# A change to a kernel

A Trainium2 kernel in raw Bass. Each change is traced through the code before it is run; then its result is given, and at the end why.

## The inputs

From the reference program:

~~~python
kernel_name = 'mk_gnn_ffn_d1_gnn_r32_7e50d7'
~~~

The reference program's inputs, by name, type and shape:

~~~text
x: float32 [3125, 256]
src: int32 [50000]
dst: int32 [50000]
L0_gnn_conv_weight: float32 [256, 256]
L0_gnn_conv_bias: float32 [256]
L0_gnn_self_weight: float32 [256, 256]
L0_gnn_bias: float32 [256]
L0_gnn_gamma: float32 [256]
L0_gnn_beta: float32 [256]
L0_ffn_gate_w: float32 [256, 8]
L0_ffn_gate_b: float32 [8]
L0_ffn_w1: float32 [8, 256, 1024]
L0_ffn_b1: float32 [8, 1024]
L0_ffn_w2: float32 [8, 1024, 256]
L0_ffn_b2: float32 [8, 256]
~~~

## The kernel

This version passes the check below. Parts that the changes do not touch are left out, as marked.

~~~python
from contextlib import ExitStack
from math import ceil
import concourse.bass as bass
from concourse import mybir
ALU = mybir.AluOpType
ACT = mybir.ActivationFunctionType
AX_X = mybir.AxisListType.X
F32 = mybir.dt.float32
F32R = mybir.dt.float32r
BF16 = mybir.dt.bfloat16
I32 = mybir.dt.int32
NT = 25
MARGIN = 4
BATCH = 8
CG = 4
DPG = 4
DB = 2
TB = 3
XG = 5
EPS = 1e-5
ROUND = 12582912.0
NOWHERE = 1.0e6
FLT_MAX = 3.4028234663852886e38
CAPACITY_FACTOR = 1.25
INFINITE = 1.0e4
LG = 4
T_BANKS = (5, 6, 7)
COUNTS = {14: 0, 20: 1}
EXPS = {15: 0, 21: 1}
E_BANKS = (4, 1)
L_BANKS = (2, 3, 2)
def gnn_then_moe(nc, x, src, dst, conv_w, conv_b, self_w, self_b, gamma, beta,
                 gate_w, gate_b, w1, b1, w2, b2, out):
    N, D = x.shape
    E = src.shape[0]
    NX, _, F = w1.shape
    NP = N // NT
    NCH = E // NP
    CPT = NCH // NT
    WIN = CPT + 2 * MARGIN
    RING = 2 * CPT
    NB = WIN // BATCH
    KD = D // 128
    KF = F // 128
    CAP = max(1, ceil(CAPACITY_FACTOR * N / NX))
    SLOTS = 512
    SP4 = ceil(CAP / 4)
    SC = 4 * SP4
    TOK, PRB, RES = D, D + 1, D + 4
    ROW = RES + D
    GRP = 100
    NG = NCH // GRP
    HALVES = ((0, KD * F), (KD * F, KD * F + KF * D))
    BN_POOL = (1, 2, 3)
    ROUTES = ((0, 2 * LG), (2 * LG, 4 * LG), (4 * LG, NT))
    NQ = ceil(NT / LG)
    TX = NT // XG
    DC = NCH // (CG * DPG)
    NDEG = CG * DPG
    def owner(t):
        if t // TX == XG - 1:
            return "dve"
        return "pool" if t // TX >= 1 and t % TX >= 2 else "act"
    def h2_count(who, tiles):
        return sum(owner(t) == who for t in range(tiles))
    assert NT * NP == N and NCH * NP == E and CPT * NT == NCH and SC <= SLOTS
    assert WIN % BATCH == 0 and MARGIN * 2 == BATCH and NT % 2 == 1 and NX % 2 == 0
    table = nc.dram_tensor("message_table", (N, D), F32).ap()
    slots = nc.dram_tensor("dispatched_rows", (NX * SLOTS, ROW), F32).ap()
    with ExitStack() as ctx:
        def sb(name, shape, dt=F32):
            return ctx.enter_context(nc.sbuf_tensor(name, shape, dt))
        def sem(name):
            return ctx.enter_context(nc.semaphore(name))
        FB = 4
# ... lines 76 to 81 left out
            def __init__(self, start, size):
                self.at, self.end = arena_at + start, arena_at + start + size
            def place(self, name, shape, dt=F32):
                size = 2 if dt == BF16 else 4
                for n in shape[1:]:
                    size *= n
                t = nc.alloc_sbuf_tensor_at(name, shape, dt, offset=self.at)
                self.at += ceil(size / 32) * 32
                assert self.at <= self.end, name
                return t
        starts = [0, part_a, part_a + part_b, part_a + part_b + part_c, part_a + part_b + part_c + part_d,
                  part_a + part_b + part_c + part_d + part_e]
        def part(n):
            return Part(starts[n], (part_a, part_b, part_c, part_d, part_e, part_f)[n])
        XY = part(0).place("XY", [NP, NT, ROW])
        Y = XY[:, :, 0:D]
        X = XY[:, :, RES:ROW]
        Z = part(1).place("Z", [NP, NT, D])
        G = part(2).place("G", [NP, RING, D])
        OH = part(3).place("OH", [NP, WIN, NP])
# ... lines 102 to 105 left out
        wcs = p.place("wcs", [128, KD, 2 * D])
        lanes = p.place("lanes", [NP, NP, DC], BF16)
        erow = p.place("erow", [GRP, 2, NG, NP], I32)
        erow_f = p.place("erow_f", [GRP, 2, NG, NP])
        h5 = p.place("h5", [NP, TX, D])
# ... lines 111 to 125 left out
        R = p.place("R", [SP4, 2, 4, D])
# ... lines 127 to 135 left out
        def w1_of(a):
            return a[:, 0:KD * F].rearrange("p (k f) -> p k f", k=KD)
        def w2_of(a):
            return a[:, KD * F:].rearrange("p (k d) -> p k d", k=KF)
        empty = sb("empty", [SP4, 1, ROW])
        ident = sb("ident", [128, 128])
# ... lines 142 to 152 left out
        b1r = sb("b1r", [NX * KF, 128])
        b1c = sb("b1c", [128, NX * KF])
        dstT = sb("dstT", [NP, NCH])
        srcT = sb("srcT", [NP, NCH], I32)
# ... lines 157 to 170 left out
        sqdeg = sb("sqdeg", [NT, NP])
        dinv = sb("dinv", [NP, NT])
        hT = sb("hT", [128, TB, KD, NP])
        dev = sb("dev", [NP, 2, 2, D])
        fx_idx = sb("fx_idx", [NP, 1], I32)
# ... lines 176 to 181 left out
        v25 = sb("v25", [NP, 5, NT])
        slot_i = sb("slot_i", [NP, NT], I32)
        tok_i = sb("tok_i", [SP4, 2, 4], I32)
        PS = ctx.enter_context(nc.psum_tensor("PS", [128, 8, 512], F32))
        dst_ld, src_ld = sem("dst_ld"), sem("src_ld")
        z_biased, own_added = sem("z_biased"), sem("own_added")
        x_ld = [sem(f"x_ld{g}") for g in range(XG)]
        wcs_ld, rows_ld, gate_ld, b1_ld, b2_ld = (sem(s) for s in ("wcs_ld", "rows_ld", "gate_ld", "b1_ld", "b2_ld"))
        consts, ident_ready, lanes_ready = sem("consts"), sem("ident_ready"), sem("lanes_ready")
        passed = sem("passed")
        pool_step = sem("pool_step")
        dve_step = sem("dve_step")
        act_step = sem("act_step")
        erow_conv = sem("erow_conv")
        erow_turned = sem("erow_turned")
        src_ready = sem("src_ready")
        b1_turned, b1_ready = sem("b1_turned"), sem("b1_ready")
        empties_stored = sem("empties_stored")
        var_ready, std_ready, rstd_ready = sem("var_ready"), sem("std_ready"), sem("rstd_ready")
        h_ready, xh_ready, h_turned, hT_ready, xw_done, xw_copied = (
            sem(s) for s in ("h_ready", "xh_ready", "h_turned", "hT_ready", "xw_done", "xw_copied"))
        onehot_deg, deg_counted, degsqrt, degsqrt_turned, dinv_ready = (
            sem(s) for s in ("onehot_deg", "deg_counted", "degsqrt", "degsqrt_turned", "dinv_ready"))
        y_scaled = [sem(f"y_scaled{g}") for g in range(CG)]
        table_stored = sem("table_stored")
        idx_staged = sem("idx_staged")
        gathered = [sem(f"gathered{s}") for s in range(RING)]
        missed, missed_sum, flag_ready = sem("missed"), sem("missed_sum"), sem("flag_ready")
        dloc_ready, onehots, batch_done, z_done = (
            sem(s) for s in ("dloc_ready", "onehots", "batch_done", "z_done"))
        fx_staged, fx_gathered, fx_onehot, fx_mm, fx_added = (
            sem(s) for s in ("fx_staged", "fx_gathered", "fx_onehot", "fx_mm", "fx_added"))
        fx_located, fx_dev, fx_squared, fx_summed = (
            sem(s) for s in ("fx_located", "fx_dev", "fx_squared", "fx_summed"))
        tile_summed, shift_ready, dev_ready, squared, dev_summed, bn_scale, bnstd, bn_rows, bn_part, x2_ready = (
            sem(s) for s in ("tile_summed", "shift_ready", "dev_ready", "squared", "dev_summed", "bn_scale", "bnstd",
                             "bn_rows", "bn_part", "x2_ready"))
        out_init = sem("out_init")
        var2_ready, std2_ready, nmr_ready, h2_turned, h2T_ready = (
            sem(s) for s in ("var2_ready", "std2_ready", "nmr_ready", "h2_turned", "h2T_ready"))
        h2_ready = {who: sem(f"h2_ready_{who}") for who in ("act", "pool", "dve")}
        logits_done, logits_copied, logits_turned = (
            sem(s) for s in ("logits_done", "logits_copied", "logits_turned"))
        shifted, exped, picked, counted, slots_ready, probs_ready, scattered = (
            sem(s) for s in ("shifted", "exped", "picked", "counted", "slots_ready", "probs_ready", "scattered"))
        raw_ld = [sem(f"raw_ld{half}") for half in range(2)]
        w_hi_ready, w_lo_ready = sem("w_hi_ready"), sem("w_lo_ready")
        r_ld = [sem(f"r_ld{b}") for b in range(2)]
        tail_ld = [sem(f"tail_ld{b}") for b in range(2)]
        r_turned, buf_hi_ready, buf_lo_ready, hid_done, hid_relu, hid_hi_ready, hid_lo_ready = (
            sem(s) for s in ("r_turned", "buf_hi_ready", "buf_lo_ready", "hid_done", "hid_relu", "hid_hi_ready",
                             "hid_lo_ready"))
        ffn_done, y_copied, y_ready, yb_free = (sem(s) for s in ("ffn_done", "y_copied", "y_ready", "yb_free"))
        placed = [sem(f"placed{b}") for b in range(2)]
        NCONST = 10
        block = ctx.enter_context(nc.Block())
        def one(n):
            return bass.ds(n, 1)
        def hold(eng, s, n):
            eng.wait_ge(s, n)
            eng.sem_inc(passed, 1)
        def past(n):
            return n + 1
        def free(g, k):
            return TX * g + max(0, k - 1)
        @block.sync
        def _(sp):
            def edge_list(a):
                return a.rearrange("(k p j) -> p k j", k=NG, j=NP)
            sp.dma_start(erow[:, 0], edge_list(dst)).then_inc(dst_ld, 16)
            xt = x.rearrange("(t p) d -> p t d", p=NP)
            for g in range(XG):
                sp.dma_start(X[:, g * TX:(g + 1) * TX, :], xt[:, g * TX:(g + 1) * TX, :]).then_inc(x_ld[g], 16)
                if g == 0:
                    sp.dma_start(erow[:, 1], edge_list(src)).then_inc(src_ld, 16)
            def weights(e, first=False):
                sources = (w1[one(e)].rearrange("a (k p) f -> p (a k) f", p=128),
                           w2[one(e)].rearrange("a (k p) d -> p (a k) d", p=128))
                for half, (place, source) in enumerate(zip((w1_of(raw), w2_of(raw)), sources)):
                    if not first:
                        sp.wait_ge(w_hi_ready, 2 * e - 1 + half)
                        sp.wait_ge(w_lo_ready, 2 * e - 1 + half)
                    sp.dma_start(place, source).then_inc(raw_ld[half], 16)
            def load_rows(e, b):
                sp.dma_start(R[:, b], slots[bass.ds(e * SLOTS, SC), 0:D]
                             .rearrange("(p j) c -> p j c", j=4)).then_inc(r_ld[b], 16)
            def load_tail(e, b):
                sp.dma_start(tail[:, b], slots[bass.ds(e * SLOTS, SC), D:ROW]
                             .rearrange("(p j) c -> p j c", j=4)).then_inc(tail_ld[b], 16)
# ... lines 271 to 285 left out
            for g in range(XG):
                sp.wait_ge(x2_ready, g + 1)
                sp.dma_start(ot[:, g * TX:(g + 1) * TX, :], X[:, g * TX:(g + 1) * TX, :]).then_inc(out_init, 16)
            sp.wait_ge(scattered, 16 * NT)
# ... lines 290 to 295 left out
            def inputs(e, b):
                sp.wait_ge(r_turned, e - 1)
                load_rows(e, b)
                weights(e)
            def tokens(e, i, b):
                sp.wait_ge(y_ready, e - 1)
                load_tail(e, b)
                sp.wait_ge(placed[b], 64 * i)
                sp.sem_inc(yb_free, 1)
# ... lines 305 to 316 left out
        def _(pool):
            pool.memset(ident[:], 0.0).then_inc(pool_step, 1)
            pool.memset(upper[:], 1.0).then_inc(pool_step, 1)
            pool.memset(ones[:], 1.0).then_inc(consts, 1)
# ... lines 321 to 346 left out
            pool.memset(empty[:, :, TOK], NOWHERE).then_inc(consts, 1)
            pool.wait_ge(dinv_ready, 1)
            pool.wait_ge(xw_copied, past(CG * TX))
            a, z = (CG - 1) * TX, CG * TX
            pool.tensor_tensor(Y[:, a:z, :], Y[:, a:z, :],
                               dinv[:, a:z].unsqueeze(2).to_broadcast([NP, TX, D]), ALU.mult).then_inc(y_scaled[CG - 1], 1)
            pool.wait_ge(table_stored, 16 * XG)
            def gather_half(half, i):
# ... lines 355 to 384 left out
            with pool.If(late > 0):
                with pool.Fori(0, NCH) as c:
                    hold(pool, fx_staged, c + 1)
                    pool.indirect_dma_start(
                        out=G[:, 0, :], out_offset=None, in_=table,
                        in_offset=bass.IndirectOffsetOnAxis(ap=fx_idx[:, 0:1], axis=0)).then_inc(fx_gathered, 16)
            pool.wait_ge(bn_rows, 1)
            for n, g in enumerate(BN_POOL):
                piece = Z[:, g * TX:(g + 1) * TX, :]
# ... lines 394 to 396 left out
                pool.tensor_tensor(piece, piece, bnr[:, 3].unsqueeze(1).to_broadcast([NP, TX, D]),
                                   ALU.add).then_inc(bn_part, 1)
            for t in range(NT):
                if owner(t) == "pool":
# ... lines 401 to 418 left out
            def low_parts(e, b):
                for half, (a, z) in enumerate(HALVES):
                    hold(pool, w_hi_ready, 2 * e + half + 1)
                    pool.tensor_tensor(w_lo[b][:, a:z], raw[:, a:z], w_hi[b][:, a:z].bitcast(F32),
                                       ALU.subtract).then_inc(w_lo_ready, 1)
            def place_rows(e, b):
                hold(pool, y_ready, e + 1)
                for j in range(4):
                    pool.indirect_dma_start(
                        out=out, out_offset=bass.IndirectOffsetOnAxis(ap=tok_i[:, b, j:j + 1], axis=0),
                        in_=yb[:, b, j, :], in_offset=None,
                        bounds_check=N - 1, oob_is_err=False).then_inc(placed[b], 16)
# ... lines 431 to 436 left out
            place_rows(NX - 1, 1)
        @block.scalar
        def _(act):
            for k in range(KD):
                act.dma_start(wcs[:, k, 0:D], conv_w[k * 128:(k + 1) * 128, :]).then_inc(wcs_ld, 16)
                act.dma_start(wcs[:, k, D:2 * D], self_w[k * 128:(k + 1) * 128, :]).then_inc(wcs_ld, 16)
            for c, v in enumerate((conv_b, self_b, gamma, beta)):
                act.dma_start(rows[:, c], v.rearrange("(a d) -> a d", a=1).to_broadcast([NP, D])).then_inc(rows_ld, 16)
            act.dma_start(wg[:], gate_w.rearrange("(k p) e -> p k e", p=128)).then_inc(gate_ld, 16)
            act.dma_start(gb[:], gate_b.rearrange("(e a) -> e a", a=1)).then_inc(gate_ld, 16)
            act.dma_start(b1r[:], b1.rearrange("e (f p) -> (e f) p", p=128)).then_inc(b1_ld, 16)
            for s in (hT_ready, xw_copied):
                act.sem_inc(s, 1)
            act.wait_ge(consts, NCONST)
            for g in range(XG):
                act.wait_ge(var_ready, g + 1)
                act.activation(std[:, g * TX:(g + 1) * TX], mv[:, g * TX:(g + 1) * TX, 1], ACT.Sqrt,
                               bias=eps[0:NP, 0:1]).then_inc(std_ready, 1)
            def copy_hT(g, k):
                act.wait_ge(h_turned, past(TX * g + k + 1))
                act.wait_ge(xw_done, past(free(g, k)))
                act.activation(hT[:, k % 2], PS[:, 3 + k % 2, 0:KD * NP].rearrange("p (k n) -> p k n", k=KD),
                               ACT.Copy).then_inc(hT_ready, 1)
            def copy_xw(g, k, scaled):
                t = one(TX * g + k)
                act.wait_ge(xw_done, past(TX * g + k + 1))
                act.activation(Y[:, t, :].rearrange("p a d -> p (a d)"), PS[0:NP, 5 + k % 2, 0:D], ACT.Copy,
                               scale=dinv[:, t] if scaled else 1.0).then_inc(xw_copied, 1)
            def first_lap(g, scaled):
                copy_hT(g, 0)
                for k in range(1, TX):
                    copy_hT(g, k)
                    copy_xw(g, k - 1, scaled)
                copy_xw(g, TX - 1, scaled)
            with act.Fori(0, CG) as g:
                first_lap(g, False)
            act.wait_ge(erow_turned, 2)
            act.activation(srcT[:], PS[0:NP, 1, 0:NCH], ACT.Copy).then_inc(src_ready, 1)
            act.wait_ge(src_ready, 1)
            def stage(i, half, first=False):
                if not first:
                    for s in range(half * CPT, (half + 1) * CPT):
                        act.wait_ge(gathered[s], 16 * i)
                act.activation(idx[:, half * CPT:(half + 1) * CPT],
                               srcT[:, bass.ds(RING * i + half * CPT, CPT)], ACT.Copy).then_inc(idx_staged, 1)
            stage(0, 0, True)
            stage(0, 1, True)
            act.wait_ge(deg_counted, DB + NDEG)
            act.activation(sqdeg[:], PS[0:NT, 2, 0:NP], ACT.Sqrt).then_inc(degsqrt, 1)
            act.wait_ge(dinv_ready, 1)
            for g in range(CG, XG):
                first_lap(g, True)
            def layernorm(g, first, k):
                act.wait_ge(h_turned, past(TX * (g - 1) + k + 1))
                t = one(first + k)
                act.activation(h5[:, k], X[:, t, :].rearrange("p a d -> p (a d)"), ACT.Identity, bias=nmr[:, t],
                               scale=rstd[:, t]).then_inc(h_ready, 1)
            act.wait_ge(nmr_ready, 1)
            for k in range(TX):
                layernorm(XG, 0, k)
            act.wait_ge(b1_turned, 1)
            act.activation(b1c[:], PS[:, 7, 0:NX * KF], ACT.Copy).then_inc(b1_ready, 1)
            def copy_self(g, first, k):
                act.wait_ge(xw_done, past(TX * g + k + 1))
                act.activation(Z[:, one(first + k), :].rearrange("p a d -> p (a d)"), PS[0:NP, 5 + k % 2, 0:D],
                               ACT.Copy).then_inc(xw_copied, 1)
            def second_lap(g, first, last=False):
                for k in range(TX):
                    copy_hT(g, k)
                    if k >= 1:
                        copy_self(g, first, k - 1)
                    if not last:
                        layernorm(g + 1, first + TX, k)
                copy_self(g, first, TX - 1)
            with act.Fori(XG, 2 * XG - 1) as g:
                second_lap(g, TX * (g - XG))
            second_lap(2 * XG - 1, NT - TX, last=True)
            def high_parts(e, b):
                for half, (a, z) in enumerate(HALVES):
                    act.wait_ge(raw_ld[half], 16 * (e + 1))
                    act.activation(w_hi[b][:, a:z], raw[:, a:z], ACT.Copy).then_inc(w_hi_ready, 1)
            def square(t, b, done):
                act.wait_ge(dev_ready, t + 1)
                act.activation(dev[:, b, 1], dev[:, b, 0], ACT.Square).then_inc(done, 1)
            def two_squares(i):
                stage(i, 0)
                square(2 * i - 2, 0, squared)
                stage(i, 1)
                square(2 * i - 1, 1, squared)
# ... lines 526 to 536 left out
            with act.If(late > 0):
                with act.Fori(0, NT) as t:
                    act.wait_ge(fx_dev, t + 1)
                    act.activation(dev[:, 0, 1], dev[:, 0, 0], ACT.Square).then_inc(fx_squared, 1)
            act.wait_ge(bn_scale, 1)
            act.activation(bnr[:, 1], bnr[:, 0], ACT.Sqrt, bias=eps[0:NP, 0:1]).then_inc(bnstd, 1)
            act.wait_ge(gate_ld, 32)
            def copy_h2T(t):
                act.wait_ge(h2_turned, t + 1)
                if t >= TB:
                    act.wait_ge(logits_done, t - TB + 1)
                act.activation(hT[:, t % TB], PS[:, T_BANKS[t % TB], 0:KD * NP].rearrange("p (k n) -> p k n", k=KD),
                               ACT.Copy).then_inc(h2T_ready, 1)
            def copy_logits(q):
                n = min(LG, NT - LG * q)
                act.wait_ge(logits_done, LG * q + n)
                if q >= 2:
                    act.wait_ge(logits_turned, q - 1)
                act.activation(lgT[:, q % 2, 0:n * NP], PS[0:NX, E_BANKS[q % 2], 0:n * NP], ACT.Identity,
                               bias=gb[:]).then_inc(logits_copied, 1)
            def exp_part(n):
                t0, t1 = ROUTES[n]
                act.wait_ge(shifted, n + 1)
                act.activation(t8b[:, t0:t1], t8a[:, t0:t1], ACT.Exp).then_inc(exped, 1)
            def copy_tile(t):
                copy_h2T(t)
                if t % LG == AFTER - 1 and t >= LG:
                    copy_logits(t // LG - 1)
                if t in EXPS:
                    exp_part(EXPS[t])
            AFTER = 2
# ... lines 568 to 584 left out
            exp_part(len(ROUTES) - 1)
            act.wait_ge(b1_ready, 1)
            def high_rows(e):
                act.wait_ge(r_turned, e + 1)
                act.activation(buf_hi[:], PS[:, 0:KD, 0:SC], ACT.Copy).then_inc(buf_hi_ready, 1)
            def hidden(e):
                for f in range(KF):
                    act.wait_ge(hid_done, KF * e + f + 1)
                    act.wait_ge(hid_lo_ready, past(KF * e + f - 1) if f >= 2 else past(KF * e))
                    act.activation(hid[:, f % 2], PS[:, 2 + f % 2, 0:SC], ACT.Relu,
                                   bias=b1c[:, one(KF * e + f)]).then_inc(hid_relu, 1)
                    act.wait_ge(hid_relu, KF * e + f + 1)
                    act.wait_ge(ffn_done, past(e))
                    act.activation(hid_hi[:, f], hid[:, f % 2], ACT.Copy).then_inc(hid_hi_ready, 1)
            high_rows(0)
            act.wait_ge(scattered, 16 * NT)
            act.wait_ge(out_init, 16 * XG)
            hidden(0)
            high_parts(1, 1)
            high_rows(1)
            with act.Fori(1, NX // 2) as i:
                for b in range(2):
                    hidden(2 * i - 1 + b)
                    high_rows(2 * i + b)
                    high_parts(2 * i + b, b)
            hidden(NX - 1)
        @block.tensor
        def _(pe):
            for s in (h_turned, xw_done, ffn_done):
                pe.sem_inc(s, 1)
            pe.sem_inc(deg_counted, DB)
            pe.wait_ge(ident_ready, 1)
            idn = ident[0:NP, 0:NP]
            def turn_edges(which):
                pe.wait_ge(erow_conv, which + 1)
                for k in range(NG):
                    mm = pe.transpose(PS[0:NP, which, k * GRP:(k + 1) * GRP], erow_f[:, which, k],
                                      ident[0:GRP, 0:GRP])
                mm.then_inc(erow_turned, 1)
            turn_edges(0)
            def turn_h(g, k):
                pe.wait_ge(h_ready, TX * g + k + 1)
                pe.wait_ge(hT_ready, past(free(g, k)))
                for c in range(KD):
                    mm = pe.transpose(PS[:, 3 + k % 2, c * NP:(c + 1) * NP], h5[:, k, c * 128:(c + 1) * 128], idn)
                mm.then_inc(h_turned, 1)
            def times_w(g, k, which):
                pe.wait_ge(hT_ready, past(TX * g + k + 1))
                pe.wait_ge(xw_copied, past(free(g, k)))
                for c in range(KD):
                    mm = pe.matmul(PS[0:NP, 5 + k % 2, 0:D], hT[:, k % 2, c], wcs[:, c, which * D:(which + 1) * D],
                                   start=(c == 0), stop=(c == KD - 1))
                mm.then_inc(xw_done, 1)
            def count(g, b):
                pe.wait_ge(onehot_deg, DPG * g + b + 1)
                for k in range(DC):
                    mm = pe.matmul(PS[0:NT, 2, 0:NP], onq[:, b % DB, :, k], onr[:, b % DB, :, k],
                                   start=False, stop=False, skip_group_check=True)
                mm.then_inc(deg_counted, 1)
            pe.wait_ge(consts, NCONST)
            pe.matmul(PS[0:NT, 2, 0:NP], ones[0:1, 0:NT], ones[0:1, :], start=True, stop=False, skip_group_check=True)
            turn_edges(1)
            pe.wait_ge(wcs_ld, 16 * 2 * KD)
            def products(g, which, counting=False):
                turn_h(g, 0)
                for k in range(TX):
                    if k + 1 < TX:
                        turn_h(g, k + 1)
                    times_w(g, k, which)
                    if counting and k >= TX - DPG:
                        count(g, k - (TX - DPG))
            with pe.Fori(0, CG) as g:
                products(g, 0, counting=True)
            pe.wait_ge(degsqrt, 1)
            pe.transpose(PS[0:NP, 0, 0:NT], sqdeg[:], ident[0:NT, 0:NT]).then_inc(degsqrt_turned, 1)
            for g in range(CG, XG):
                products(g, 0)
            pe.wait_ge(b1_ld, 16)
            pe.transpose(PS[:, 7, 0:NX * KF], b1r[:], ident[0:NX * KF, 0:NX * KF]).then_inc(b1_turned, 1)
            with pe.Fori(XG, 2 * XG) as g:
                products(g, 1)
            pe.wait_ge(b1_ready, 1)
            pe.wait_ge(dinv_ready, 1)
            def aggregate(t, par, start, skip, end, wraps):
                for b in range(NB):
                    pe.wait_ge(onehots, NB * t + b + 1)
                    for k in range(b * BATCH, (b + 1) * BATCH):
                        if k < skip or k >= end:
                            continue
                        c = start + k
                        pe.wait_ge(gathered[c % RING], 16 * (wraps + c // RING + 1))
                        if k == skip:
                            if not isinstance(t, int) or t >= 2:
                                pe.wait_ge(z_done, t - 1)
                        mm = pe.matmul(PS[0:NP, par, 0:D], OH[:, k], G[:, c % RING, :],
                                       start=(k == skip), stop=(k == end - 1))
                    mm.then_inc(batch_done, 1)
            def sum_dev(t, b, ready, stop=False):
                pe.wait_ge(ready, t + 1)
                for c in range(2):
                    mm = pe.matmul(PS[0:NP, 2 + c, 0:D], ones[:], dev[:, b, c], start=False, stop=stop,
                                   skip_group_check=True)
                return mm
            def zero_sums():
                for c in range(2):
                    pe.matmul(PS[0:NP, 2 + c, 0:D], nought[:], rows[:, 0], start=True, stop=False,
                              skip_group_check=True)
# ... lines 692 to 694 left out
            pe.wait_ge(z_done, 1)
            pe.matmul(PS[0:NP, 7, 0:D], ones[:], Z[:, 0, :], start=True, stop=True).then_inc(tile_summed, 1)
            zero_sums()
            def two_tiles(i):
                aggregate(2 * i, 0, -MARGIN, 0, WIN, i)
                sum_dev(2 * i - 2, 0, squared).then_inc(dev_summed, 1)
                aggregate(2 * i + 1, 1, half, 0, WIN, i)
                sum_dev(2 * i - 1, 1, squared).then_inc(dev_summed, 1)
            two_tiles(1)
            pe.wait_ge(missed, 1)
# ... lines 705 to 707 left out
            aggregate(NT - 1, 0, -MARGIN, 0, CPT + MARGIN, NT // 2)
            sum_dev(NT - 3, 0, squared).then_inc(dev_summed, 1)
            sum_dev(NT - 2, 1, squared).then_inc(dev_summed, 1)
            sum_dev(NT - 1, 0, squared, stop=True).then_inc(dev_summed, 1)
            pe.wait_ge(flag_ready, 1)
            late = pe.value_load(flag[0:1, 0:1], min_val=0, max_val=E)
# ... lines 714 to 723 left out
            def turn_h2(t):
                pe.wait_ge(h2_ready[owner(t)], h2_count(owner(t), t + 1))
                if t >= TB:
                    pe.wait_ge(h2T_ready, t - TB + 1)
                for k in range(KD):
                    mm = pe.transpose(PS[:, T_BANKS[t % TB], k * NP:(k + 1) * NP], Y[:, t, k * 128:(k + 1) * 128], idn)
                mm.then_inc(h2_turned, 1)
            def logits(t):
                q, n = t // LG, t % LG
                pe.wait_ge(h2T_ready, t + 1)
                if n == 0 and q >= 2:
                    pe.wait_ge(logits_copied, q - 1)
                for k in range(KD):
                    mm = pe.matmul(PS[0:NX, E_BANKS[q % 2], n * NP:(n + 1) * NP], wg[:, k], hT[:, t % TB, k],
                                   start=(k == 0), stop=(k == KD - 1))
                mm.then_inc(logits_done, 1)
            def turn_logits(q):
                pe.wait_ge(logits_copied, q + 1)
                for t in range(LG * q, min(NT, LG * (q + 1))):
                    bank = next(b for b, (_, t1) in zip(L_BANKS, ROUTES) if t < t1)
                    mm = pe.transpose(PS[0:NP, bank, t * NX:(t + 1) * NX],
                                      lgT[:, q % 2, (t % LG) * NP:(t % LG + 1) * NP], ident[0:NX, 0:NX])
                mm.then_inc(logits_turned, 1)
            def count_tokens(n):
                t0, t1 = ROUTES[n]
                pe.wait_ge(picked, n + 1)
                counts = PS[0:NP, 0, 0:NT * NX].rearrange("p (t e) -> p t e", e=NX)
                pe.matmul(counts[:, t0:t1], upper[:], pick[:, t0:t1], start=True, stop=False, skip_group_check=True)
                for t in range(t1 - 1):
                    a = max(t + 1, t0)
                    mm = pe.matmul(counts[:, a:t1], ones_bf[:], pick[:, t].unsqueeze(1).to_broadcast([NP, t1 - a, NX]),
                                   start=False, stop=(t == t1 - 2), skip_group_check=True)
                mm.then_inc(counted, 1)
            for t in range(NT):
                turn_h2(t)
# ... lines 759 to 770 left out
            def turn_rows(e, i, b):
                pe.wait_ge(r_ld[b], 16 * (i + 1))
                for j in range(4):
                    for k in range(KD):
                        mm = pe.transpose(PS[:, k, j * SP4:(j + 1) * SP4], R[:, b, j, k * 128:(k + 1) * 128],
                                          ident[0:SP4, 0:SP4])
                mm.then_inc(r_turned, 1)
            def hidden(e, b):
                pe.wait_ge(buf_hi_ready, e + 1)
# ... lines 780 to 783 left out
                for f in range(KF):
                    cols = slice(f * 128, (f + 1) * 128)
                    if f >= 2:
                        pe.wait_ge(hid_relu, KF * e + f - 1)
                    for k in range(KD):
                        pe.matmul(PS[:, 2 + f % 2, 0:SC], h[:, k, cols], buf_hi[:, k], start=(k == 0), stop=False)
                        pe.matmul(PS[:, 2 + f % 2, 0:SC], h[:, k, cols], buf_lo[:, k], start=False, stop=False)
                        mm = pe.matmul(PS[:, 2 + f % 2, 0:SC], l[:, k, cols], buf_hi[:, k],
                                       start=False, stop=(k == KD - 1))
                    mm.then_inc(hid_done, 1)
            def results(e, b):
                pe.wait_ge(w_hi_ready, 2 * e + 2)
# ... lines 796 to 798 left out
                for f in range(KF):
                    pe.wait_ge(hid_lo_ready, past(KF * e + f + 1))
                    for j in range(4):
                        cols = slice(j * SP4, (j + 1) * SP4)
# ... lines 803 to 805 left out
                        mm = pe.matmul(o, hid_lo[:, f, cols], h[:, f], start=False, stop=(f == KF - 1))
                mm.then_inc(ffn_done, 1)
            turn_rows(0, 0, 0)
            hidden(0, 0)
# ... lines 810 to 818 left out
            hidden(NX - 1, 1)
            results(NX - 1, 1)
        @block.vector
        def _(dve):
            done = [0]
            def link(ins):
                done[0] += 1
                ins.then_inc(dve_step, 1)
                dve.wait_ge(dve_step, done[0])
            def flat(a):
                return a.rearrange("p a d -> p (a d)")
            for s in (y_copied, hid_lo_ready):
                dve.sem_inc(s, 1)
            dve.sem_inc(yb_free, 2)
            dve.wait_ge(dst_ld, 16)
            dve.tensor_copy(erow_f[:, 0], erow[:, 0]).then_inc(erow_conv, 1)
            def layer_stats(g, ready):
                for t in range(g * TX, (g + 1) * TX):
                    ins = dve.bn_stats(stats[:, t], X[:, t, :])
                link(ins)
                for t in range(g * TX, (g + 1) * TX):
                    ins = dve.bn_aggr(mv[:, t], stats[:, t])
                ins.then_inc(ready, 1)
            def layer_rstd(g, root):
                dve.wait_ge(root, g + 1)
                return dve.reciprocal(rstd[:, g * TX:(g + 1) * TX], std[:, g * TX:(g + 1) * TX])
            for g in range(XG):
                dve.wait_ge(x_ld[g], 16)
                layer_stats(g, var_ready)
                if g == 0:
                    dve.wait_ge(erow_turned, 1)
                    link(dve.tensor_copy(dstT[:], PS[0:NP, 0, 0:NCH]))
                    link(dve.tensor_scalar(qf[:], dstT[:], 1.0 / NP, 0.5 / NP - 0.5, ALU.mult, ALU.add))
                    link(dve.tensor_scalar(rf[:], qf[:], ROUND, None, ALU.add))
# ... lines 853 to 856 left out
                if g == 1:
                    dve.wait_ge(src_ld, 16)
                    dve.tensor_copy(erow_f[:, 1], erow[:, 1]).then_inc(erow_conv, 1)
                if g >= 1:
                    layer_rstd(g - 1, std_ready).then_inc(rstd_ready, TX)
# ... lines 862 to 866 left out
            dve.tensor_scalar(rstd1[:], rstd[:], 1.0, None, ALU.add).then_inc(nmr_ready, 1)
            def layernorm(g, first):
                dve.wait_ge(h_turned, past(TX * g))
                for k in range(TX):
                    dve.tensor_scalar(h5[:, k], flat(X[:, one(first + k), :]), mv[:, one(first + k), 0],
                                      rstd[:, one(first + k)], ALU.subtract, ALU.mult).then_inc(h_ready, 1)
            with dve.Fori(0, CG) as g:
                layernorm(g, TX * g)
                for b in range(DPG):
                    dve.wait_ge(deg_counted, DPG * g + b + 1)
                    c = bass.ds(DC * (DPG * g + b), DC)
                    dve.tensor_tensor(onq[:, b % DB], q_bf[:, c].unsqueeze(1).to_broadcast([NP, NT, DC]),
                                      lanes[:, 0:NT], ALU.is_equal)
                    dve.tensor_tensor(onr[:, b % DB], r_bf[:, c].unsqueeze(1).to_broadcast([NP, NP, DC]), lanes[:],
                                      ALU.is_equal).then_inc(onehot_deg, 1)
            layernorm(CG, TX * CG)
            dve.wait_ge(degsqrt_turned, 1)
            dve.reciprocal(dinv[:], PS[0:NP, 0, 0:NT]).then_inc(dinv_ready, 1)
            dve.wait_ge(dinv_ready, 1)
            dve.wait_ge(xw_copied, past((CG - 1) * TX))
            for g in range(CG - 1):
                a, z = g * TX, (g + 1) * TX
                dve.tensor_tensor(Y[:, a:z, :], Y[:, a:z, :], dinv[:, a:z].unsqueeze(2).to_broadcast([NP, TX, D]),
                                  ALU.mult).then_inc(y_scaled[g], 1)
            def onehot_tile(t, par, skip, end, first=False):
                n = end - skip
                dve.tensor_scalar(dloc[:, par, skip:end], dstT[:, bass.ds(CPT * t - MARGIN + skip, n)],
                                  tile0[:, one(t)], None, ALU.subtract).then_inc(dloc_ready, 1)
                dve.wait_ge(dloc_ready, t + 1)
                for b in range(NB):
                    if not first:
                        dve.wait_ge(batch_done, NB * (t - 1) + b + 1)
                    for k in range(max(skip, b * BATCH), min(end, (b + 1) * BATCH)):
                        ins = dve.tensor_scalar(OH[:, k], lane[:], dloc[:, par, k:k + 1], None, ALU.is_equal)
                    ins.then_inc(onehots, 1)
            onehot_tile(0, 0, MARGIN, WIN, first=True)
            dve.wait_ge(nmr_ready, 2)
            dve.wait_ge(rows_ld, 64)
# ... lines 905 to 920 left out
            def own_messages(t):
                dve.scalar_tensor_tensor(out=flat(Z[:, one(t), :]), in0=flat(Y[:, one(t), :]), scalar=dinv[:, one(t)],
                                         in1=flat(Z[:, one(t), :]), op0=ALU.mult, op1=ALU.add).then_inc(own_added, 1)
            def finish_tile(t, par):
                dve.wait_ge(own_added, t + 1)
                dve.wait_ge(batch_done, NB * (t + 1))
                dve.scalar_tensor_tensor(out=flat(Z[:, one(t), :]), in0=PS[0:NP, par, 0:D], scalar=dinv[:, one(t)],
                                         in1=flat(Z[:, one(t), :]), op0=ALU.mult, op1=ALU.add).then_inc(z_done, 1)
            def deviate(t, b, first=False):
                if not first:
                    dve.wait_ge(dev_summed, t - 1)
                dve.tensor_tensor(dev[:, b, 0], flat(Z[:, one(t), :]), shift[:], ALU.subtract).then_inc(dev_ready, 1)
            dve.memset(nought[:], 0.0)
            link(dve.memset(XY[:, :, D:RES], 0.0))
# ... lines 935 to 941 left out
            finish_tile(1, 1)
            dve.wait_ge(tile_summed, 1)
            link(dve.tensor_scalar(shift[:], PS[0:NP, 7, 0:D], 1.0 / NP, None, ALU.mult))
            dve.wait_ge(z_done, 2)
# ... lines 946 to 956 left out
            def next_tile(t, b):
                onehot_tile(t, b, 0, WIN)
                own_messages(t)
                finish_tile(t - 1, 1 - b)
                dve.wait_ge(z_done, t - 1)
                deviate(t - 2, b)
# ... lines 963 to 982 left out
            with dve.If(late > 0):
                with dve.Fori(0, NCH) as c:
                    dve.tensor_scalar(fx_loc[:], tile0[:], -1.0, qf[:, one(c)], ALU.mult, ALU.add) \
                       .then_inc(fx_located, 1)
                    dve.tensor_copy(fx_idx[:], srcT[:, one(c)]).then_inc(fx_staged, 1)
                    with dve.Fori(0, NT) as t:
                        dve.wait_ge(fx_located, c + 1)
# ... lines 990 to 995 left out
                        dve.wait_ge(fx_added, NT * c + t + 1)
                dve.wait_ge(dev_summed, NT)
                with dve.Fori(0, NT) as t:
                    dve.tensor_tensor(dev[:, 0, 0], flat(Z[:, one(t), :]), shift[:], ALU.subtract).then_inc(fx_dev, 1)
                    hold(dve, fx_summed, t + 1)
            dve.wait_ge(dev_summed, NT)
            link(dve.tensor_scalar(bnr[:, 3], PS[0:NP, 2, 0:D], 1.0 / N, None, ALU.mult))
            dve.tensor_tensor(shift[:], shift[:], bnr[:, 3], ALU.add)
            link(dve.tensor_tensor(bnr[:, 2], bnr[:, 3], bnr[:, 3], ALU.mult))
            dve.scalar_tensor_tensor(out=bnr[:, 0], in0=PS[0:NP, 3, 0:D], scalar=1.0 / N, in1=bnr[:, 2],
                                     op0=ALU.mult, op1=ALU.subtract).then_inc(bn_scale, 1)
            dve.wait_ge(bnstd, 1)
            link(dve.reciprocal(bnr[:, 2], bnr[:, 1]))
            link(dve.tensor_tensor(bnr[:, 2], bnr[:, 2], rows[:, 2], ALU.mult))
            link(dve.tensor_tensor(bnr[:, 3], shift[:], bnr[:, 2], ALU.mult))
            dve.tensor_tensor(bnr[:, 3], rows[:, 3], bnr[:, 3], ALU.subtract).then_inc(bn_rows, 1)
            dve.wait_ge(bn_rows, 1)
            def layer_norms(g):
                link(layer_rstd(g, std2_ready))
                a, z = g * TX, (g + 1) * TX
                dve.scalar_tensor_tensor(out=nmr[:, a:z], in0=mv[:, a:z, 0], scalar=-1.0, in1=rstd[:, a:z],
                                         op0=ALU.mult, op1=ALU.mult).then_inc(nmr_ready, 1)
            def scale_and_shift(g):
                piece = Z[:, g * TX:(g + 1) * TX, :]
                link(dve.tensor_tensor(piece, piece, bnr[:, 2].unsqueeze(1).to_broadcast([NP, TX, D]), ALU.mult))
                link(dve.tensor_tensor(piece, piece, bnr[:, 3].unsqueeze(1).to_broadcast([NP, TX, D]), ALU.add))
            scale_and_shift(0)
            for g in range(XG):
                a, z = g * TX, (g + 1) * TX
                if g in BN_POOL:
                    dve.wait_ge(bn_part, g - BN_POOL[0] + 1)
                dve.scalar_tensor_tensor(out=X[:, a:z, :], in0=Z[:, a:z, :], scalar=0.0, in1=X[:, a:z, :],
                                         op0=ALU.max, op1=ALU.add).then_inc(x2_ready, 1)
                dve.wait_ge(x2_ready, g + 1)
                layer_stats(g, var2_ready)
                if g >= 1:
# ... lines 1032 to 1038 left out
                def wide(a):
                    return a.unsqueeze(2).to_broadcast([NP, t1 - t0, NX])
# ... lines 1041 to 1062 left out
            def probabilities(n):
                t0, t1 = ROUTES[n]
                dve.wait_ge(exped, n + 1)
                link(dve.tensor_reduce(v25[:, 4, t0:t1], t8b[:, t0:t1], AX_X, ALU.add))
                dve.reciprocal(XY[:, t0:t1, PRB], v25[:, 4, t0:t1]).then_inc(probs_ready, 1)
            choose(0)
            place(0)
# ... lines 1070 to 1080 left out
            def low_rows(e):
                dve.wait_ge(buf_hi_ready, e + 1)
                dve.tensor_tensor(buf_lo[:], PS[:, 0:KD, 0:SC], buf_hi[:].bitcast(F32),
                                  ALU.subtract).then_inc(buf_lo_ready, 1)
            def low_hidden(e):
                for f in range(KF):
                    dve.wait_ge(hid_hi_ready, KF * e + f + 1)
                    dve.tensor_tensor(hid_lo[:, f], hid[:, f % 2], hid_hi[:, f].bitcast(F32),
                                      ALU.subtract).then_inc(hid_lo_ready, 1)
            base, LINKS = done[0], 7
            def take_results(e, b):
                dve.wait_ge(ffn_done, past(e + 1))
                dve.wait_ge(yb_free, e + 1)
                for j in range(4):
                    dve.tensor_tensor(yb[:, b, j], PS[0:SP4, 4 + j, 0:D], flat(b2row[:, one(e), :]),
                                      ALU.add).then_inc(y_copied, 1)
            def finish(e, i, b):
                n = 0
                def then(ins):
                    nonlocal n
                    n += 1
                    ins.then_inc(dve_step, 1)
                    hold(dve, dve_step, LINKS * e + (base + n))
# ... lines 1104 to 1140 left out
INPUTS = ["x", "src", "dst", "L0_gnn_conv_weight", "L0_gnn_conv_bias", "L0_gnn_self_weight", "L0_gnn_bias",
          "L0_gnn_gamma", "L0_gnn_beta", "L0_ffn_gate_w", "L0_ffn_gate_b", "L0_ffn_w1", "L0_ffn_b1",
          "L0_ffn_w2", "L0_ffn_b2"]
def kernel(**inputs):
# ... lines 1145 to 1149 left out
    for name in INPUTS:
        a = np.ascontiguousarray(inputs[name])
        arrays[f"in_{name}"] = a
        args.append(nc.dram_tensor(f"in_{name}", a.shape, mybir.dt.from_np(a.dtype), kind="ExternalInput").ap())
    shape = arrays["in_x"].shape
    args.append(nc.dram_tensor("out", shape, F32, kind="ExternalOutput").ap())
# ... lines 1156 to 1159 left out
~~~

## The check

Each version is built for the chip and then run in the instruction-level simulator with its race detector on. The run must end, and the outputs must be finite and agree with the reference within bounds. A version can fail by a data race, a semaphore race, a deadlock, NaN or inf, wrong values, a read of memory that it has not written, or a refusal by the build. The simulator fills memory that was never written with NaN and refuses most reads of bytes that still belong to an earlier tile. The race detector takes semaphore waits and drains, with what follows from them, as order. Queue order serves between TensorE's matmuls and transposes, except in the row-tile case below; on another engine it does not order a compute instruction's write after an earlier compute instruction's read, whatever the distance. It also counts as data races, when nothing orders them, two engines on one PSUM bank and 32-partition quadrant, reads included; two matmuls from different row tiles of one tiling mode into one bank and quadrant; and two Pool instructions in which different Q7 cores both read or both write the same 16 partitions, the cores being counted from each operand's start partition. A wait on an engine's compute instruction covers its earlier compute instructions. Most reads of SBUF or PSUM bytes last written under another tensor's name are refused, padding included.

## Change 1, to the kernel above

~~~diff
--- before.py
+++ after.py
@@ -24,6 +24,9 @@
 CAPACITY_FACTOR = 1.25
 INFINITE = 1.0e4
 LG = 4
+CREDIT = 3
+BUFFER = (0, 1, 0, 1, 2)
+H_BANKS, W_BANKS = (3, 4, 1), (5, 6, 7)
 T_BANKS = (5, 6, 7)
 COUNTS = {14: 0, 20: 1}
 EXPS = {15: 0, 21: 1}
@@ -191,7 +194,6 @@
         passed = sem("passed")
         pool_step = sem("pool_step")
         dve_step = sem("dve_step")
-        act_step = sem("act_step")
         erow_conv = sem("erow_conv")
         erow_turned = sem("erow_turned")
         src_ready = sem("src_ready")
@@ -213,8 +215,8 @@
             sem(s) for s in ("fx_staged", "fx_gathered", "fx_onehot", "fx_mm", "fx_added"))
         fx_located, fx_dev, fx_squared, fx_summed = (
             sem(s) for s in ("fx_located", "fx_dev", "fx_squared", "fx_summed"))
-        tile_summed, shift_ready, dev_ready, squared, dev_summed, bn_scale, bnstd, bn_rows, bn_part, x2_ready = (
-            sem(s) for s in ("tile_summed", "shift_ready", "dev_ready", "squared", "dev_summed", "bn_scale", "bnstd",
+        tile_summed, dev_ready, squared, dev_summed, bn_scale, bnstd, bn_rows, bn_part, x2_ready = (
+            sem(s) for s in ("tile_summed", "dev_ready", "squared", "dev_summed", "bn_scale", "bnstd",
                              "bn_rows", "bn_part", "x2_ready"))
         out_init = sem("out_init")
         var2_ready, std2_ready, nmr_ready, h2_turned, h2T_ready = (
@@ -241,9 +243,10 @@
             eng.wait_ge(s, n)
             eng.sem_inc(passed, 1)
         def past(n):
-            return n + 1
+            return n + CREDIT
         def free(g, k):
-            return TX * g + max(0, k - 1)
+            earlier = [n for n in range(-TX, k) if BUFFER[n % TX] == BUFFER[k]]
+            return TX * g + earlier[-1] + 1
         @block.sync
         def _(sp):
             def edge_list(a):
@@ -446,7 +449,9 @@
             act.dma_start(gb[:], gate_b.rearrange("(e a) -> e a", a=1)).then_inc(gate_ld, 16)
             act.dma_start(b1r[:], b1.rearrange("e (f p) -> (e f) p", p=128)).then_inc(b1_ld, 16)
             for s in (hT_ready, xw_copied):
-                act.sem_inc(s, 1)
+                act.sem_inc(s, CREDIT)
+            act.wait_ge(b1_turned, 1)
+            act.activation(b1c[:], PS[:, 7, 0:NX * KF], ACT.Copy).then_inc(b1_ready, 1)
             act.wait_ge(consts, NCONST)
             for g in range(XG):
                 act.wait_ge(var_ready, g + 1)
@@ -455,12 +460,12 @@
             def copy_hT(g, k):
                 act.wait_ge(h_turned, past(TX * g + k + 1))
                 act.wait_ge(xw_done, past(free(g, k)))
-                act.activation(hT[:, k % 2], PS[:, 3 + k % 2, 0:KD * NP].rearrange("p (k n) -> p k n", k=KD),
+                act.activation(hT[:, BUFFER[k]], PS[:, H_BANKS[BUFFER[k]], 0:KD * NP].rearrange("p (k n) -> p k n", k=KD),
                                ACT.Copy).then_inc(hT_ready, 1)
             def copy_xw(g, k, scaled):
                 t = one(TX * g + k)
                 act.wait_ge(xw_done, past(TX * g + k + 1))
-                act.activation(Y[:, t, :].rearrange("p a d -> p (a d)"), PS[0:NP, 5 + k % 2, 0:D], ACT.Copy,
+                act.activation(Y[:, t, :].rearrange("p a d -> p (a d)"), PS[0:NP, W_BANKS[BUFFER[k]], 0:D], ACT.Copy,
                                scale=dinv[:, t] if scaled else 1.0).then_inc(xw_copied, 1)
             def first_lap(g, scaled):
                 copy_hT(g, 0)
@@ -471,7 +476,7 @@
             with act.Fori(0, CG) as g:
                 first_lap(g, False)
             act.wait_ge(erow_turned, 2)
-            act.activation(srcT[:], PS[0:NP, 1, 0:NCH], ACT.Copy).then_inc(src_ready, 1)
+            act.activation(srcT[:], PS[0:NP, 0, 0:NCH], ACT.Copy).then_inc(src_ready, 1)
             act.wait_ge(src_ready, 1)
             def stage(i, half, first=False):
                 if not first:
@@ -494,11 +499,9 @@
             act.wait_ge(nmr_ready, 1)
             for k in range(TX):
                 layernorm(XG, 0, k)
-            act.wait_ge(b1_turned, 1)
-            act.activation(b1c[:], PS[:, 7, 0:NX * KF], ACT.Copy).then_inc(b1_ready, 1)
             def copy_self(g, first, k):
                 act.wait_ge(xw_done, past(TX * g + k + 1))
-                act.activation(Z[:, one(first + k), :].rearrange("p a d -> p (a d)"), PS[0:NP, 5 + k % 2, 0:D],
+                act.activation(Z[:, one(first + k), :].rearrange("p a d -> p (a d)"), PS[0:NP, W_BANKS[BUFFER[k]], 0:D],
                                ACT.Copy).then_inc(xw_copied, 1)
             def second_lap(g, first, last=False):
                 for k in range(TX):
@@ -618,21 +621,25 @@
             def turn_edges(which):
                 pe.wait_ge(erow_conv, which + 1)
                 for k in range(NG):
-                    mm = pe.transpose(PS[0:NP, which, k * GRP:(k + 1) * GRP], erow_f[:, which, k],
+                    mm = pe.transpose(PS[0:NP, 0, k * GRP:(k + 1) * GRP], erow_f[:, which, k],
                                       ident[0:GRP, 0:GRP])
                 mm.then_inc(erow_turned, 1)
             turn_edges(0)
+            pe.wait_ge(b1_ld, 16)
+            pe.transpose(PS[:, 7, 0:NX * KF], b1r[:], ident[0:NX * KF, 0:NX * KF]).then_inc(b1_turned, 1)
             def turn_h(g, k):
                 pe.wait_ge(h_ready, TX * g + k + 1)
                 pe.wait_ge(hT_ready, past(free(g, k)))
                 for c in range(KD):
-                    mm = pe.transpose(PS[:, 3 + k % 2, c * NP:(c + 1) * NP], h5[:, k, c * 128:(c + 1) * 128], idn)
+                    mm = pe.transpose(PS[:, H_BANKS[BUFFER[k]], c * NP:(c + 1) * NP],
+                                      h5[:, k, c * 128:(c + 1) * 128], idn)
                 mm.then_inc(h_turned, 1)
             def times_w(g, k, which):
                 pe.wait_ge(hT_ready, past(TX * g + k + 1))
                 pe.wait_ge(xw_copied, past(free(g, k)))
                 for c in range(KD):
-                    mm = pe.matmul(PS[0:NP, 5 + k % 2, 0:D], hT[:, k % 2, c], wcs[:, c, which * D:(which + 1) * D],
+                    mm = pe.matmul(PS[0:NP, W_BANKS[BUFFER[k]], 0:D], hT[:, BUFFER[k], c],
+                                   wcs[:, c, which * D:(which + 1) * D],
                                    start=(c == 0), stop=(c == KD - 1))
                 mm.then_inc(xw_done, 1)
             def count(g, b):
@@ -645,6 +652,7 @@
             pe.matmul(PS[0:NT, 2, 0:NP], ones[0:1, 0:NT], ones[0:1, :], start=True, stop=False, skip_group_check=True)
             turn_edges(1)
             pe.wait_ge(wcs_ld, 16 * 2 * KD)
+            pe.wait_ge(b1_ready, 1)
             def products(g, which, counting=False):
                 turn_h(g, 0)
                 for k in range(TX):
@@ -656,14 +664,11 @@
             with pe.Fori(0, CG) as g:
                 products(g, 0, counting=True)
             pe.wait_ge(degsqrt, 1)
-            pe.transpose(PS[0:NP, 0, 0:NT], sqdeg[:], ident[0:NT, 0:NT]).then_inc(degsqrt_turned, 1)
+            pe.transpose(PS[0:NP, 2, 0:NT], sqdeg[:], ident[0:NT, 0:NT]).then_inc(degsqrt_turned, 1)
             for g in range(CG, XG):
                 products(g, 0)
-            pe.wait_ge(b1_ld, 16)
-            pe.transpose(PS[:, 7, 0:NX * KF], b1r[:], ident[0:NX * KF, 0:NX * KF]).then_inc(b1_turned, 1)
             with pe.Fori(XG, 2 * XG) as g:
                 products(g, 1)
-            pe.wait_ge(b1_ready, 1)
             pe.wait_ge(dinv_ready, 1)
             def aggregate(t, par, start, skip, end, wraps):
                 for b in range(NB):
@@ -828,7 +833,7 @@
             def flat(a):
                 return a.rearrange("p a d -> p (a d)")
             for s in (y_copied, hid_lo_ready):
-                dve.sem_inc(s, 1)
+                dve.sem_inc(s, CREDIT)
             dve.sem_inc(yb_free, 2)
             dve.wait_ge(dst_ld, 16)
             dve.tensor_copy(erow_f[:, 0], erow[:, 0]).then_inc(erow_conv, 1)
@@ -881,7 +886,7 @@
                                       ALU.is_equal).then_inc(onehot_deg, 1)
             layernorm(CG, TX * CG)
             dve.wait_ge(degsqrt_turned, 1)
-            dve.reciprocal(dinv[:], PS[0:NP, 0, 0:NT]).then_inc(dinv_ready, 1)
+            dve.reciprocal(dinv[:], PS[0:NP, 2, 0:NT]).then_inc(dinv_ready, 1)
             dve.wait_ge(dinv_ready, 1)
             dve.wait_ge(xw_copied, past((CG - 1) * TX))
             for g in range(CG - 1):
~~~

### Trace

1. The hunks in order.
   - Constants: `CREDIT = 3`, `BUFFER = (0, 1, 0, 1, 2)`, `H_BANKS = (3, 4, 1)` and `W_BANKS = (5, 6, 7)` are added.
   - Semaphores `act_step` and `shift_ready` are removed.
   - `past(n)` becomes `n + CREDIT`, and `free(g, k)` is computed from `BUFFER`.
   - Scalar start: `hT_ready` and `xw_copied` are raised by CREDIT. The b1c copy from bank 7 moves to the front.
   - `copy_hT`, `copy_xw`, `copy_self`: buffer and banks come from `BUFFER`, with hT indices 0 to 2 and banks 3, 4, 1 and 5, 6, 7.
   - `srcT` is read from bank 0 instead of bank 1.
   - Tensor: `turn_edges` writes bank 0 both times. The b1 transpose moves up, and so does the `b1_ready` wait. `turn_h` and `times_w` use the new banks. The sqdeg transpose goes to bank 2.
   - Vector: `y_copied` and `hid_lo_ready` are raised by CREDIT, and dinv is read from bank 2.

2. Removed names. Does a printed line still use `act_step` or `shift_ready`? `act_step` appears only in its own creation line. `shift_ready` appears only in its tuple, and the new tuple drops the name on both sides. No use is printed. Some left-out lines cannot be checked for either.

3. The new `free`, by hand.
   - k = 0: BUFFER is 0. In n = -5..-1, n % 5 runs over 0..4, so buffer 0 stands at n = -5 and -3. The last is -3, and free is 5g - 2.
   - k = 1: buffer 1 is at -4 and -2, so free is 5g - 1.
   - k = 2: the last earlier use is n = 0, so free is 5g + 1.
   - k = 3: free is 5g + 2.
   - k = 4: buffer 2 was last used at n = -1, so free is 5g.
   
   Each value is the count of uses up to and including the previous user of that buffer. The smallest value is -2 at g = 0, and `past(-2)` is 1, so a CREDIT of 3 keeps every wait positive. hT has TB = 3 slots, so `hT[:, BUFFER[k]]` stays inside it.

4. Bank 0 used for both edge lists. Does the second `turn_edges` overwrite dst columns that Vector still reads? `link(dve.tensor_copy(dstT[:], PS[0:NP, 0, 0:NCH]))` runs at g == 0 and is followed by a wait on `dve_step`. The second `erow_conv` increment comes at g == 1, and `turn_edges(1)` waits for `erow_conv` of 2. The read is over before the overwrite.

5. The moved b1 work. `b1_ld` is raised by a DMA that Scalar issues ahead of its new `act.wait_ge(b1_turned, 1)`. TensorE needs only `ident_ready`, `erow_conv` of 1 and `b1_ld` before its transpose into bank 7. Scalar then copies bank 7 and raises `b1_ready`, which TensorE awaits before `products`, where bank 7 next serves as `W_BANKS[2]`. No cycle arises here, and the copy of bank 7 precedes its reuse.

6. The credit on each semaphore that is compared through `past`. In the printed lines these are `h_turned`, `hT_ready`, `xw_done`, `xw_copied`, `ffn_done` and `hid_lo_ready`; `y_copied` receives the same start credit. Who gives the starting value?
   - Scalar: `act.sem_inc(s, CREDIT)` on `hT_ready` and `xw_copied`, giving 3.
   - Vector: `dve.sem_inc(s, CREDIT)` on `y_copied` and `hid_lo_ready`, giving 3.
   - TensorE: `for s in (h_turned, xw_done, ffn_done):` followed by `pe.sem_inc(s, 1)`.
   
   Is that last line changed by a hunk? The TensorE hunk begins at `def turn_edges(which):`, below it. The hunk before it ends in `second_lap`. The line offset is +3 after the `second_lap` hunk and +3 at the start of the TensorE hunk, so nothing between them changes. The three TensorE semaphores therefore start at 1, while their waits now expect 3.

7. First trip on Vector. After the statistics, `with dve.Fori(0, CG) as g:` calls `layernorm(g, TX * g)`. Its first line is `dve.wait_ge(h_turned, past(TX * g))`, which at g = 0 is `h_turned >= 3`. The semaphore holds 1. It rises only through `mm.then_inc(h_turned, 1)` in `turn_h`. In the old kernel the same wait was for 1 and passed at once.

8. TensorE at that moment. Once `consts`, both edge turns, `wcs_ld` and `b1_ready` are met, it enters `products(0, 0)` and `turn_h(0, 0)`. Its first line is `pe.wait_ge(h_ready, TX * g + k + 1)`, that is `h_ready >= 1`. Printed increments of `h_ready` are in Vector's `layernorm`, which stands behind the wait of step 7, and in Scalar's `layernorm`, called only after its first laps. TensorE cannot issue the transpose that would raise `h_turned`.

9. Scalar at that moment. It finishes the Sqrt loop and enters `first_lap(0, False)`, then `copy_hT(0, 0)`: `act.wait_ge(h_turned, past(TX * g + k + 1))` asks for 4. It holds at 1 too. So Scalar does not reach its own `layernorm`, nor anything else that could raise `h_ready`. The three engines wait on one another: Vector on `h_turned`, TensorE on `h_ready`, Scalar on `h_turned`.

10. Could something else free the ring? Suppose Vector's h5 tiles were ready. TensorE would do `turn_h(0, 0)` and `turn_h(0, 1)`, whose waits on `hT_ready` (1 and 2) are met by 3. `h_turned` would then be 3. `times_w(0, 0)` waits for `hT_ready >= past(1)`, which is 4, and Scalar's copy waits for `h_turned >= 4`. The ring closes again two steps later, so the shortfall of 2 is fatal at two places. Pool's printed lines touch `h_turned` nowhere. The left-out Vector lines before `layernorm` are not visible, but the old code balanced exactly with a credit of 1.

11. Remaining places, briefly.
    - `xw_done` starts at 1. `copy_hT(0, 0)` needs `past(-2)` = 1, but `copy_hT(0, 1)` needs `past(-1)` = 2, which is also short.
    - `ffn_done` starts at 1 while Scalar's `hidden` asks for `past(e)`, which is 3 at e = 0. `results` for expert 0 awaits `hid_lo_ready`, which follows from that very copy, so this would be another stop later on.
    - The sqdeg transpose into bank 2 comes after `degsqrt`, which Scalar raises once it has read bank 2, and Vector reads it after `degsqrt_turned`. This one is ordered.
    - Bank 1, now `H_BANKS[2]`, is no longer written by `turn_edges`, so the new tile does not clash with srcT.

12. Weighing. The bank moves and `free` hold up. The unchanged TensorE credit of 1 against waits shifted by 3 stops Vector, TensorE and Scalar at the first group of layer norms, on every schedule. No race was found on the path before it. The forecast is a hang at `dve.wait_ge(h_turned, past(TX * g))` with g = 0.

Verdict before the run: it deadlocks (chance of passing: 2 in 100).

### Result

The version deadlocked.

~~~text
DeadlockException: Deadlock detected!
simulate(): machine quiescent with 5 timeline(s) still parked — deadlock:
  Core 0: PE waits for ACT, ACT waits for PE.
  The program has branches, so an instruction said to be still to come may never run.
  Core 0: PE is stuck at I-1828 (EventSemaphore, just before kernel.py:634): h_ready (Sem129) is 0 and must be >= 1. ACT I-960 (Activation, kernel.py:497) would add 1, but comes 46 instructions after I-856, where ACT is stuck; 19 more instructions would add to it.
  Core 0: ACT is stuck at I-856 (RegisterAlu, just before kernel.py:463): h_turned (Sem131) is 1 and must be >= 4. PE I-1830 (Matmult, kernel.py:634) would add 1, but comes 2 instructions after I-1828, where PE is stuck; 14 more instructions would add to it.
  Core 0: PL is stuck at I-267 (EventSemaphore, just before kernel.py:354): dinv_ready (Sem139) is 0 and must be >= 1. DVE I-3884 (Reciprocal, kernel.py:889) would add 1, but comes 42 instructions after I-5140, where DVE is stuck.
  Core 0: DVE is stuck at I-5140 (FusedRegOps, just before kernel.py:876): h_turned (Sem131) is 1 and must be >= 3. PE I-1830 (Matmult, kernel.py:634) would add 1, but comes 2 instructions after I-1828, where PE is stuck; 14 more instructions would add to it.
  Core 0: SP is stuck at I-103 (DMACopy, kernel.py:285): y_scaled0 (Sem140) is 0 and must be >= 1. DVE I-3887 (TensorTensor, kernel.py:894) would add 1, but comes 44 instructions after I-5140, where DVE is stuck.
~~~

## Trying a fix

Steps 6 to 9 found this: `pe.sem_inc(s, 1)` gives the 1 in `h_turned (Sem131) is 1`, against DVE's 3 and ACT's 4, while PE waits for `h_ready`. The repair must supply `CREDIT` there, which also mends `xw_done` and `ffn_done`.

~~~diff
--- before.py
+++ after.py
@@ -615,5 +615,5 @@
         def _(pe):
             for s in (h_turned, xw_done, ffn_done):
-                pe.sem_inc(s, 1)
+                pe.sem_inc(s, CREDIT)
             pe.sem_inc(deg_counted, DB)
             pe.wait_ge(ident_ready, 1)
~~~

Vector's first wait becomes 3 against 3, so `h_ready` rises, TensorE transposes and Scalar's wait for 4 is met. Every printed `past` wait then counts exactly its own work. The open risk is bank 7: `tile_summed` writes it after `copy_self` last reads it, and that order likely rests on left-out waits for `xw_copied`. Left-out waits on `y_copied` must likewise use `past`. Both seem likely, so a pass is expected. Chance of passing: 87 in 100.

The patched version passed the check.

The run confirms the cure in the simulator (the patched version was not run on a chip): raising the three credits gives each wait the start it assumes, adds no order and gives up no part of the change. The forecast's bank 7 and `y_copied` worries were guesses at left-out lines, and the check met no fault there. The bank moves and the new `free` passed only together, so neither is proven alone.

## Why change 1 failed

The deciding rule comes from the code: every semaphore compared through `past` must start at the constant that `past` adds. Before the change `past` added 1 and each of these semaphores was raised by 1, so the two sides matched. The Trainium skill's page "Debugging Trainium Hangs" lists unsatisfiable semaphore waits as a cause of hangs, so a chip would hang as well (not run).

The trace in hindsight. The forecast of a hang was right. Step 6 decided it by asking who gives each `past` semaphore its starting value and finding `pe.sem_inc(s, 1)` unchanged; steps 7 to 9 hold and close the ring. The shortfalls of `xw_done` and `ffn_done` in step 11 come from the same line, and the patched version has neither. Its pass also supports, in the simulator, the bank moves and the `free` arithmetic of steps 3, 4, 5 and 11.

To carry over. When a change alters a constant offset in a shared wait helper such as `past`, list every semaphore that is compared through it and check that each engine's starting increment was altered by the same amount.
